# Later, just-in-time splitting of expert weights in the tile loop, with the matching weight waits on the Pool and Vector engines

A Trainium2 kernel in raw Bass, reviewed for correctness before it was run.

## The reference

~~~python
import numpy as np
import jax
import jax.numpy as jnp
def _softmax(x, axis=-1):
    return jax.nn.softmax(x, axis=axis)
def _gelu(x):
    return jax.nn.gelu(x, approximate=True)
def _silu(x):
    return jax.nn.silu(x)
def _sigmoid(x):
    return jax.nn.sigmoid(x)
def _layernorm(x, axis=-1, eps=1e-05):
    m = jnp.mean(x, axis=axis, keepdims=True)
    v = jnp.var(x, axis=axis, keepdims=True)
    return (x - m) / jnp.sqrt(v + eps)
def _scatter_add(tgt, idx, src, axis=0):
    return tgt.at[idx].add(src)
def _segment_sum(src, seg, n):
    return jax.ops.segment_sum(src, seg, n)
kernel_name = 'mk_adaln_ffn_d1_seqx_r4_f331c0'
def setup_inputs(seed: int=0):
    np.random.seed(seed)
    _w = jnp.asarray
    def _rec_inputs():
        import jax
        import jax.numpy as jnp
        _rk = jax.random.key(seed)
        x = -7.109e-05 + 0.9999 * jax.random.normal(jax.random.fold_in(_rk, 1), (16, 256, 256), jnp.float32)
        _lenS = 256 - jax.random.randint(jax.random.fold_in(_rk, 7), (16,), 0, max(1, 256 // 4) + 1, jnp.int32)
        _lenS2 = 256 - jax.random.randint(jax.random.fold_in(_rk, 8), (16,), 0, max(1, 256 // 4) + 1, jnp.int32)
        cond_1024 = 0.00386106 + 1.00199 * jax.random.normal(jax.random.fold_in(_rk, 11), (16, 256), jnp.float32)
        return (x, cond_1024)
    x, cond_1024 = _rec_inputs()
    def _L0_cond_setup():
        import jax, jax.numpy as jnp
        import numpy as np
        import math
        IN_F = 256
        OUT_F = 256
        B = 16
        L = 1024
        key = jax.random.key(seed)
        k1, k2, k3 = jax.random.split(key, 3)
        Efou = jax.random.normal(k1, (B, L, IN_F), dtype=jnp.float32)
        y = jax.random.normal(k2, (B, IN_F), dtype=jnp.float32)
        weight = jax.random.normal(k3, (1, OUT_F, IN_F, 1), dtype=jnp.float32)
        return {'Efou': Efou, 'y': y, 'weight': weight}
    _L0_cond_all = _L0_cond_setup()
    _L0_cond_in = {k: v for k, v in _L0_cond_all.items() if k in ('weight',)}
    del _L0_cond_all
    def _L0_ffn_setup():
        import jax, jax.numpy as jnp
        import numpy as np
        NUM_EXPERTS = 8
        TOP_K = 2
        key = jax.random.key(seed)
        ks = jax.random.split(key, 6)
        B, S, D, F = (2, 512, 256, 1024)
        E = NUM_EXPERTS
        sd = 1.0 / np.sqrt(D)
        sf = 1.0 / np.sqrt(F)
        return {'x': jax.random.normal(ks[0], (B, S, D), dtype=jnp.float32), 'gate_w': jax.random.normal(ks[1], (E, D), dtype=jnp.float32) * sd, 'w1': jax.random.uniform(ks[2], (F, E, D), dtype=jnp.float32, minval=-sd, maxval=sd), 'b1': jax.random.uniform(ks[3], (E, F), dtype=jnp.float32, minval=-sd, maxval=sd), 'w2': jax.random.uniform(ks[4], (D, E, F), dtype=jnp.float32, minval=-sf, maxval=sf), 'b2': jax.random.uniform(ks[5], (E, D), dtype=jnp.float32, minval=-sf, maxval=sf)}
    _L0_ffn_all = _L0_ffn_setup()
    _L0_ffn_in = {k: v for k, v in _L0_ffn_all.items() if k in ('gate_w', 'w1', 'b1', 'w2', 'b2')}
    del _L0_ffn_all
    return {'x': x, 'cond_1024': cond_1024, 'L0_cond_weight': _L0_cond_in['weight'], 'L0_ffn_gate_w': _L0_ffn_in['gate_w'], 'L0_ffn_w1': _L0_ffn_in['w1'], 'L0_ffn_b1': _L0_ffn_in['b1'], 'L0_ffn_w2': _L0_ffn_in['w2'], 'L0_ffn_b2': _L0_ffn_in['b2']}
def reference(x, cond_1024, L0_cond_weight, L0_ffn_gate_w, L0_ffn_w1, L0_ffn_b1, L0_ffn_w2, L0_ffn_b2):
    import jax
    import jax.numpy as jnp
    def _L0_cond_ref(Efou, y, weight):
        import jax, jax.numpy as jnp
        import numpy as np
        import math
        IN_F = 256
        OUT_F = 256
        B = 16
        L = 1024
        b, img_size, in_f = Efou.shape
        out_f = weight.shape[1]
        scale = 1.0 / math.sqrt(in_f)
        w = scale * weight[:, :, :, 0] * y[:, None, :]
        dnorm = jax.lax.rsqrt(jnp.sum(w * w, axis=2, keepdims=True) + 1e-08)
        w = w * dnorm
        E = Efou.reshape(b, in_f, img_size)
        x = jnp.einsum('boi,bil->bol', w, E)
        return x.reshape(b, img_size, out_f)
    def _L0_ffn_ref(x, gate_w, w1, b1, w2, b2):
        import jax, jax.numpy as jnp
        import numpy as np
        NUM_EXPERTS = 8
        TOP_K = 2
        logits = jnp.einsum('bsd,ed->bse', x, gate_w)
        probs = jax.nn.softmax(logits, axis=-1)
        topk_probs, topk_idx = jax.lax.top_k(probs, TOP_K)
        oh = jax.nn.one_hot(topk_idx, NUM_EXPERTS, dtype=x.dtype)
        h = jnp.einsum('bsd,fed,bske->bskf', x, w1, oh)
        h = h + jnp.take(b1, topk_idx, axis=0)
        h = jax.nn.gelu(h)
        y = jnp.einsum('bskf,def,bske->bskd', h, w2, oh)
        y = y + jnp.take(b2, topk_idx, axis=0)
        out = jnp.sum(y * topk_probs[..., None], axis=-2)
        return out
    x = x + _L0_ffn_ref(_L0_cond_ref(x, cond_1024, L0_cond_weight), L0_ffn_gate_w, L0_ffn_w1, L0_ffn_b1, L0_ffn_w2, L0_ffn_b2)
    return x
_drawn_inputs = setup_inputs
def setup_inputs(seed=0):
    import zlib
    import numpy as np
    out = dict(_drawn_inputs(seed))
    spreads = {}
    factors = {'L0_ffn_b1': 8.0, 'L0_ffn_b2': 6.725}
    for name, (base, spread) in spreads.items():
        noise = np.random.default_rng([zlib.crc32(name.encode()), seed]).standard_normal(out[name].shape)
        drawn = base * np.exp(spread * noise) if base else spread * noise
        out[name] = jnp.asarray(drawn.astype(out[name].dtype))
    for name, factor in factors.items():
        out[name] = (out[name] * factor).astype(out[name].dtype)
    return out
~~~

## The kernel before

This version passed the check below.

Parts that the change does not touch are left out, as marked.

~~~python
from contextlib import ExitStack
import concourse.bass as bass
from concourse import mybir
P = 128
ALU = mybir.AluOpType
ACT = mybir.ActivationFunctionType
AX = mybir.AxisListType
F32 = mybir.dt.float32
F16 = mybir.dt.float16
BF16 = mybir.dt.bfloat16
I32 = mybir.dt.int32
F16_MAX = 65504.0
VERY_LOW = -3.0e38
def moe_kernel(nc, x, x_t, y_t, cond_w_t, gate_w_t, w1, b1, w2, b2, out):
    B, S, D = x.shape
    E = gate_w_t.shape[2]
    F = w1.shape[3]
    IC = S // P
    DC = D // P
    FC = F // P
    T = B * S
    Q = T // P
    TOP = 2
    SUB = 2
    N = SUB * P
    TILES = (TOP * T + E * (N - 1)) // N
    SURE = TOP * T // N
    U = TILES * SUB
    UX = U + 2 * SUB
    ROW = D + E
    W1C = DC * F
    WC = W1C + FC * D
    PIECES = 4
    POOL_PIECES = 3
    GROUP = 4
    NG = B // GROUP
    PAIRS = B // 2
    POOL_PAIRS = 6
    BF = 512 // N
    BANKS = FC // BF
    GW = 32
    COND_SCALE = 1.0 / float(S) ** 0.5
    with ExitStack() as ctx:
        def sb(name, shape, dt):
            return ctx.enter_context(nc.sbuf_tensor(name, shape, dt))
        def sem(name):
            return ctx.enter_context(nc.semaphore(name))
# ... lines 48 to 51 left out
        HOTS = E // 2 * WC
        J = TOP * Q
        def hots(start, n):
            return w_hi[:, HOTS + J * start:HOTS + J * (start + n)].rearrange("p (j n) -> p j n", n=n)
        tokens_hot, lo_hot = hots(0, U), hots(U, P)
        stage = sb("stage", [P, PIECES, WC // PIECES], F32)
        x_rows = sb("x_rows", [P, 2, SUB, ROW], F32)
        x_hi = sb("x_hi", [P, DC, N], F16)
# ... lines 60 to 124 left out
        rows_dram = nc.dram_tensor("rows_dram", [T + N, ROW], F32, kind="Internal").ap()
        bank = [ctx.enter_context(nc.psum_tensor(f"bank{i}", [P, 512], F32)) for i in range(8)]
# ... lines 127 to 141 left out
        b2_in = sem("b2_in")
        w_in = [sem(f"w_in{i}") for i in range(PIECES)]
        gw_set = sem("gw_set")
        head_done = [sem(f"head_done{i}") for i in range(PIECES)]
        rest_done = [sem(f"rest_done{i}") for i in range(PIECES)]
        consts_ready = sem("consts_ready")
        pool_step = sem("pool_step")
# ... lines 149 to 190 left out
        FIRST = E - 1
        ROUNDS = (SURE - 1 - FIRST) // 2
        LAST = FIRST + 2 * ROUNDS
        LAST_ROUNDS = (TILES - LAST) // 2
        assert LAST + 2 * LAST_ROUNDS == TILES and LAST < SURE
        block = ctx.enter_context(nc.Block())
        def piece(t, e, i):
            width = WC // PIECES
            return t[:, e * WC + i * width:e * WC + (i + 1) * width]
        def rest_of(engine, ops, e, i):
            engine.wait_ge(head_done[i], e + 1)
            ops.tensor_tensor(piece(w_lo, e, i), stage[:, i, :], piece(w_hi, e, i),
                              ALU.subtract).then_inc(rest_done[i], 1)
        @block.sync
        def _(sp):
# ... lines 206 to 215 left out
            def load_w(e, k):
                src = (w1, w2)[k][e].rearrange("p a b -> p (a b)")
                n = PIECES // 2
                width = WC // PIECES
                for i in range(n):
                    if e > 0:
                        sp.wait_ge(rest_done[k * n + i], e)
                    sp.dma_start(stage[:, k * n + i, :],
                                 src[:, i * width:(i + 1) * width]).then_inc(w_in[k * n + i], 16)
# ... lines 225 to 248 left out
                    sp.wait_ge(consts_ready, 1)
                    for m in range(SUB):
                        pad = slice(T + m * P, T + (m + 1) * P)
                        sp.dma_start(rows_dram[pad, :], zero_row).then_inc(pad_stored, 16)
                        sp.dma_start(out[pad, :], zero_row[:, 0:D]).then_inc(pad_stored, 16)
                    sp.dma_start(b1_sb[:, :], b1).then_inc(b1_in, 16)
                if n == 3:
                    load_w(1, 0)
                if n >= 4:
                    init_out(n - 4)
            sp.wait_ge(gathered[0], 16 * SUB)
            load_w(1, 1)
            sp.dma_start(b2_sb[:, :], b2.partition_broadcast(P)).then_inc(b2_in, 16)
            for n in range(PAIRS - 4, PAIRS):
                init_out(n)
            for e in range(2, E):
                load_w(e, 0)
                load_w(e, 1)
        @block.gpsimd
        def _(pool):
            steps = [0]
            def step(ins):
                steps[0] += 1
                ins.then_inc(pool_step, 1)
                pool.wait_ge(pool_step, steps[0])
            pool.memset(gw[:, :, :], 0.0).then_inc(gw_set, 1)
            pool.memset(ident[:, :], 0.0)
            pool.memset(ones_bf[:, :], 1.0)
            pool.memset(ones[:, :], 1.0)
            pool.memset(not_first[:, :, :], 1.0)
            step(pool.memset(zero_row, 0.0))
            pool.iota(col[:, :], [[1, P]], base=0, channel_multiplier=0,
                      allow_small_or_imprecise_dtypes=True)
            pool.iota(col16[:, :], [[1, P]], base=0, channel_multiplier=0,
                      allow_small_or_imprecise_dtypes=True)
            for h in range(2):
                samples = slice(h * B // 2, (h + 1) * B // 2)
                pool.iota(payload[:, :].rearrange("p (c b) -> p c b", c=IC)[:, :, samples],
                          [[P, IC], [S, B // 2]], base=-T // 2 if h == 0 else 1,
                          channel_multiplier=1, allow_small_or_imprecise_dtypes=True)
            pool.iota(pad_row[:, :], [[0, TILES], [P, SUB]], base=T // 2, channel_multiplier=1,
                      allow_small_or_imprecise_dtypes=True)
            pool.iota(rows_of[:, U:UX], [[0, 2], [P, SUB]], base=T, channel_multiplier=1)
            pool.iota(rev[:, :], [[-1, E]], base=E, channel_multiplier=0,
                      allow_small_or_imprecise_dtypes=True)
            pool.memset(not_first[:, :, 0:1], 0.0)
            pool.affine_select(out=ident[:, :], in_=ident[:, :], compare_op=ALU.not_equal, fill=1.0,
                               base=0, pattern=[[-1, P]], channel_multiplier=1)
            step(pool.affine_select(out=before[:, :], in_=ones_bf[:, :], compare_op=ALU.is_gt,
                                    fill=0.0, base=0, pattern=[[1, P]], channel_multiplier=-1))
            pool.memset(gates[:, :, :, :], 0.0).then_inc(consts_ready, 1)
            pool.wait_ge(small_in, 48)
            def scale_pair(n):
                if n % 2 == 0:
                    pool.wait_ge(x_in[n // 2], 16 * IC)
                if n >= 2:
                    pool.wait_ge(cond_done, n - 1)
                for k in range(2):
                    b = 2 * n + k
                    last = pool.tensor_scalar(xs[:, n % 2, 1, k * D:(k + 1) * D],
                                              x_sb[:, 1, b, :], y_sb[:, 1, b:b + 1], 1.0,
                                              ALU.mult, ALU.mult)
                last.then_inc(pool_xs, 1)
            for n in range(4):
                scale_pair(n)
            rest_of(pool, pool, 0, 0)
            rest_of(pool, pool, 0, 1)
            scale_pair(4)
            scale_pair(5)
            for k in range(TOP):
                pool.wait_ge(gather_hots, k + 1)
                hot = tokens_hot[:, k * Q:(k + 1) * Q, :]
                pool.tensor_tensor(hot, hot, payload[:, :].unsqueeze(2).to_broadcast([P, Q, U]),
                                   ALU.mult).then_inc(token_hots, 1)
            rest_of(pool, pool, 0, 2)
            def pick_rows(to, t, s):
                pool.tensor_copy(to[:, s, :], rows_of[:, bass.ds(t * SUB, SUB)]).then_inc(picked, 1)
            def numbers(ap):
                return bass.IndirectOffsetOnAxis(ap=ap.bitcast(mybir.dt.uint32), axis=0)
            def gather(s):
                for m in range(SUB):
                    pool.indirect_dma_start(
                        out=x_rows[:, s, m, :], out_offset=None, in_=rows_dram,
                        in_offset=numbers(gather_at[:, s, m:m + 1])).then_inc(gathered[s], 16)
            def carry_wait():
                pool.sem_inc(pool_passed, 1)
            pool.wait_ge(tables_ready, 1)
            for s in range(2):
                pick_rows(gather_at, s, s)
            pool.wait_ge(rows_stored[0], 16 * IC * (PAIRS // 2))
            pool.wait_ge(rows_stored[1], 16 * IC * (PAIRS // 2))
            pool.wait_ge(pad_stored, 64)
            pool.wait_ge(picked, 2)
            for s in range(2):
                gather(s)
            for i in range(POOL_PIECES):
                rest_of(pool, pool, 1, i)
            def tile_step(t, s, r, expert=None):
                pick_rows(scatter_at, t, s)
                pool.wait_ge(gathered[s], 16 * SUB * (r + 1))
                pool.wait_ge(x_ready, t + 1)
                pick_rows(gather_at, t + 2, s)
                pool.wait_ge(picked, 2 * t + 4)
                carry_wait()
                gather(s)
                if expert is not None:
                    for i in range(POOL_PIECES):
                        rest_of(pool, pool, expert, i)
                pool.wait_ge(y_ready, t + 1)
                if isinstance(t, int) and t == 0:
                    pool.wait_ge(out_set, 16 * IC * PAIRS)
                if not (isinstance(t, int) and t == 0):
                    pool.wait_ge(added, 16 * SUB * t)
                carry_wait()
                for m in range(SUB):
                    pool.indirect_dma_start(
                        out=out, out_offset=numbers(scatter_at[:, s, m:m + 1]),
                        in_=y_out[:, s, m, :], in_offset=None, compute_op=ALU.add,
                    ).then_inc(added, 16)
            for t in range(FIRST):
                tile_step(t, t % 2, t // 2, t + 2 if t + 2 < E else None)
            with pool.Fori(0, ROUNDS) as r:
                for i in range(2):
                    tile_step(r * 2 + (FIRST + i), (FIRST + i) % 2, r + (FIRST + i) // 2)
            tiles = pool.value_load(used[0:1, 0:1], min_val=SURE, max_val=TILES)
            with pool.Fori(0, LAST_ROUNDS) as r:
                for i in range(2):
                    t = r * 2 + (LAST + i)
                    with pool.If(t < tiles):
                        tile_step(t, (LAST + i) % 2, r + (LAST + i) // 2)
                        pool.wait_ge(added, 16 * SUB * (t + 1))
        @block.scalar
        def _(act):
            act.wait_ge(norm_ready, 1)
            nc.scalar.activation(root[:, :, :], norm[:, :, :], ACT.Sqrt).then_inc(root_ready, 1)
            for h in range(2):
                act.wait_ge(gt_done, h + 1)
                nc.scalar.copy(gt_sb[:, h, :], ps_gt[h][:, :]).then_inc(gt_taken, 1)
            act.wait_ge(small_in, 48)
            def scale_pair(n):
                if n % 2 == 0:
                    act.wait_ge(x_in[n // 2], 16 * IC)
                if n >= 2:
                    act.wait_ge(cond_done, n - 1)
                for c in range(1 if n < POOL_PAIRS else IC):
                    for j in range(2):
                        b = 2 * n + j
                        last = nc.scalar.activation(xs[:, n % 2, c, j * D:(j + 1) * D],
                                                    x_sb[:, c, b, :], ACT.Copy,
                                                    scale=y_sb[:, c, b:b + 1])
                last.then_inc(act_xs, 1)
            scale_pair(0)
            scale_pair(1)
            act.wait_ge(shifted_ready, 1)
            nc.scalar.activation(probs[:, :, :], tmp[:, :, :], ACT.Exp).then_inc(exp_ready, 1)
            nc.scalar.activation(gelu_first[:, :], ones[:, 0:1], ACT.Gelu_apprx_tanh)
            g_v = g_all[:, :, :].rearrange("p (c b) e -> p c b e", c=IC)
            for n in range(PAIRS):
                k = n % 2
                pair = slice(2 * n, 2 * n + 2)
                if n + 2 < PAIRS:
                    scale_pair(n + 2)
                act.wait_ge(cond_done, n + 1)
                if n >= 2:
                    act.wait_ge(rows_stored[k], 16 * IC * (n // 2))
                for c in range(IC):
                    for j in range(2):
                        b = 2 * n + j
                        last = nc.scalar.activation(rows_out[:, k, c, j, 0:D],
                                                    ps_cond[k][c][:, j * D:(j + 1) * D],
                                                    ACT.Copy, scale=dn[:, c, b:b + 1])
                last.then_inc(cond_out, 1)
                if n == 0:
                    act.wait_ge(gates_ready, 1)
                nc.scalar.copy(rows_out[:, k, :, :, D:ROW], g_v[:, :, pair, :]).then_inc(gates_out, 1)
            act.wait_ge(b1_in, 16)
            act.wait_ge(tables_ready, 1)
            def gelu_tile(t):
                e = act.value_load(expert_of[0:1, bass.ds(t, 1)], min_val=0, max_val=E - 1)
                for f in range(FC):
                    j = f // BF
                    if f % BF == 0:
                        act.wait_ge(hidden, BANKS * t + j + 1)
                        if not (isinstance(t, int) and t < 1):
                            act.wait_ge(h_ready, BANKS * (t - 1) + j + 1)
                    part = slice(f % BF * N, (f % BF + 1) * N)
                    nc.scalar.activation(act_h[:, j, part], ps_h[j][:, part], ACT.Gelu_apprx_tanh,
                                         bias=b1_sb[:, bass.ds(e * FC + f, 1)]).then_inc(gelu_done, 1)
            gelu_tile(0)
            with act.Fori(1, LAST) as t:
                gelu_tile(t)
            tiles = act.value_load(used[0:1, 0:1], min_val=SURE, max_val=TILES)
            with act.Fori(LAST, TILES) as t:
                with act.If(t < tiles):
                    gelu_tile(t)
        @block.vector
        def _(dve):
            steps = [0]
            def step(ins):
                steps[0] += 1
                ins.then_inc(dve_step, 1)
                dve.wait_ge(dve_step, steps[0])
            v = nc.vector
            def over_e(ap):
                return ap.unsqueeze(2).to_broadcast([P, Q, E])
            dve.wait_ge(small_in, 48)
            v.tensor_tensor(cw_sq[:, :, :], cw[:, :, :], cw[:, :, :], ALU.mult)
            v.tensor_tensor(y_sq[:, :, :], y_sb[:, :, :], y_sb[:, :, :], ALU.mult).then_inc(sq_ready, 1)
            dve.wait_ge(norm_done, 1)
            v.tensor_scalar(norm[:, :, :], ps_norm, COND_SCALE * COND_SCALE, 1e-8,
                            ALU.mult, ALU.add).then_inc(norm_ready, 1)
            dve.wait_ge(root_ready, 1)
            step(v.reciprocal(dn[:, :, :], root[:, :, :]))
            step(v.tensor_tensor(newton[:, :, :], dn[:, :, :], dn[:, :, :], ALU.mult))
            step(v.tensor_tensor(newton[:, :, :], newton[:, :, :], norm[:, :, :], ALU.mult))
            step(v.tensor_scalar(newton[:, :, :], newton[:, :, :], -0.5 * COND_SCALE,
# ... lines 465 to 468 left out
            for h in range(2):
# ... lines 470 to 477 left out
                last.then_inc(yg_ready, 1)
            def head_of(e, i):
                dve.wait_ge(w_in[i], 16 * (e + 1))
                v.tensor_scalar(piece(w_hi, e, i), stage[:, i, :], F16_MAX, -F16_MAX,
                                ALU.min, ALU.max).then_inc(head_done[i], 1)
            dve.wait_ge(logits_done, 1)
            dn_q = dn[:, :, :].rearrange("p c b -> p (c b)")
            dve.wait_ge(consts_ready, 1)
            step(v.tensor_tensor(logits[:, :, :], ps_log.rearrange("p c (b e) -> p (c b) e", e=E),
                                 over_e(dn_q), ALU.mult))
            rev_q = rev[:, :].unsqueeze(1).to_broadcast([P, Q, E])
            step(v.tensor_reduce(top[:, :], logits[:, :, :], AX.X, ALU.max))
            v.tensor_tensor(tmp[:, :, :], logits[:, :, :], over_e(top[:, :]),
                            ALU.subtract).then_inc(shifted_ready, 1)
            step(v.tensor_tensor(first[:, :, :], logits[:, :, :], over_e(top[:, :]), ALU.is_equal))
            step(v.tensor_tensor(first[:, :, :], first[:, :, :], rev_q, ALU.mult))
            step(v.tensor_reduce(pick[:, :], first[:, :, :], AX.X, ALU.max))
            step(v.tensor_tensor(first[:, :, :], over_e(pick[:, :]), rev_q, ALU.is_equal))
            step(v.scalar_tensor_tensor(logits[:, :, :], first[:, :, :], VERY_LOW, logits[:, :, :],
                                        ALU.mult, ALU.add))
            step(v.tensor_reduce(top[:, :], logits[:, :, :], AX.X, ALU.max))
            step(v.tensor_tensor(second[:, :, :], logits[:, :, :], over_e(top[:, :]), ALU.is_equal))
            step(v.tensor_tensor(second[:, :, :], second[:, :, :], rev_q, ALU.mult))
            step(v.tensor_reduce(pick[:, :], second[:, :, :], AX.X, ALU.max))
            step(v.tensor_tensor(second[:, :, :], over_e(pick[:, :]), rev_q, ALU.is_equal))
            v.tensor_tensor(both[:, :, :].rearrange("p e q -> p q e"), first[:, :, :],
                            second[:, :, :], ALU.add).then_inc(both_ready, 1)
            dve.wait_ge(exp_ready, 1)
            step(v.tensor_reduce(total[:, :], probs[:, :, :], AX.X, ALU.add))
            step(v.reciprocal(total[:, :], total[:, :]))
            step(v.tensor_tensor(tmp[:, :, :], first[:, :, :], second[:, :, :], ALU.add))
            step(v.tensor_tensor(tmp[:, :, :], tmp[:, :, :], probs[:, :, :], ALU.mult))
            v.tensor_tensor(g_all[:, :, :], tmp[:, :, :], over_e(total[:, :]),
                            ALU.mult).then_inc(gates_ready, 1)
            head_of(0, 0)
            head_of(0, 1)
            dve.wait_ge(prefix_done, 1)
            count = ps_count.rearrange("p (e q) -> p e q", e=E)
            step(v.tensor_tensor_scan(upto[:, :, :].rearrange("p e q -> p (e q)"),
                                      not_first[:, :, :].rearrange("p e q -> p (e q)"),
                                      ps_count, 0.0, ALU.mult, ALU.add))
            step(v.tensor_scalar(count_i[:, :], upto[:, :, Q - 1], float(N - 1), None, ALU.add))
            step(v.tensor_scalar(count_i[:, :], count_i[:, :], N.bit_length() - 1, None,
                                 ALU.logical_shift_right))
            step(v.tensor_scalar(n_tiles[:, :], count_i[:, :], 1.0, None, ALU.max))
            step(v.tensor_tensor_scan(end_tile[:, :], ones[:, :], n_tiles[:, :], 0.0,
                                      ALU.mult, ALU.add))
            step(v.tensor_tensor(base[:, :], end_tile[:, :], n_tiles[:, :], ALU.subtract))
            step(v.tensor_tensor(slot_e[:, :, :], upto[:, :, :], count, ALU.subtract))
            step(v.tensor_tensor(slot_e[:, :, :], slot_e[:, :, :],
                                 ps_before.rearrange("p (e q) -> p e q", e=E), ALU.add))
            step(v.scalar_tensor_tensor(slot_e[:, :, :],
                                        base[:, :].unsqueeze(2).to_broadcast([P, E, Q]), float(N),
                                        slot_e[:, :, :], ALU.mult, ALU.add))
            slot_q = slot_e[:, :, :].rearrange("p e q -> p q e")
            for k, chosen in enumerate((first, second)):
                step(v.tensor_tensor(tmp[:, :, :], slot_q, chosen[:, :, :], ALU.mult))
                step(v.tensor_reduce(slots[:, k, :], tmp[:, :, :], AX.X, ALU.add))
            step(v.tensor_copy(slots_i[:, :], slots[:, :, :].rearrange("p k q -> p (k q)")))
            v.tensor_scalar(part_i[:, 0, :], slots_i[:, :], 7, None, ALU.logical_shift_right)
            step(v.tensor_scalar(part_i[:, 1, :], slots_i[:, :], P - 1, None, ALU.bitwise_and))
            step(v.tensor_copy(part_h[:, :, :], part_i[:, :, :]))
            for k in range(TOP):
                q = slice(k * Q, (k + 1) * Q)
                v.tensor_tensor(tokens_hot[:, q, :], col16[:, 0:U].unsqueeze(1).to_broadcast([P, Q, U]),
                                part_h[:, 0, q].unsqueeze(2).to_broadcast([P, Q, U]),
                                ALU.is_equal).then_inc(gather_hots, 1)
            for k in range(TOP):
                q = slice(k * Q, (k + 1) * Q)
                v.tensor_tensor(lo_hot[:, q, :], col16[:, :].unsqueeze(1).to_broadcast([P, Q, P]),
                                part_h[:, 1, q].unsqueeze(2).to_broadcast([P, Q, P]),
                                ALU.is_equal).then_inc(place_hots, 1)
            head_of(0, 2)
            head_of(0, 3)
            rest_of(dve, v, 0, 3)
            dve.wait_ge(slots_done, 1)
            step(v.scalar_tensor_tensor(empty[:, :], ps_rows, 0.0, pad_row[:, :],
                                        ALU.is_equal, ALU.mult))
            step(v.tensor_scalar(above[:, :], ps_rows, 0.0, -1.0, ALU.is_gt, ALU.mult))
            step(v.tensor_tensor(empty[:, :], empty[:, :], above[:, :], ALU.add))
            v.scalar_tensor_tensor(rows_of[:, 0:U], ps_rows, float(T // 2), empty[:, :],
                                   ALU.add, ALU.add)
            step(v.tensor_tensor(ended[:, :, :],
                                 end_tile[0:1, 0:E - 1].unsqueeze(1).to_broadcast([1, TILES + 1, E - 1]),
                                 col[0:1, 0:TILES + 1].unsqueeze(2).to_broadcast([1, TILES + 1, E - 1]),
                                 ALU.is_le))
            v.tensor_copy(used[:, :], end_tile[0:1, E - 1:E])
            step(v.tensor_reduce(expert_of_f[:, :], ended[:, :, :], AX.X, ALU.add))
            v.tensor_copy(expert_of[:, :], expert_of_f[:, :]).then_inc(tables_ready, 1)
            def split_x(t, s):
                e = dve.value_load(expert_of[0:1, bass.ds(t, 1)], min_val=0, max_val=E - 1)
                dve.wait_ge(turned, t + 1)
                if not (isinstance(t, int) and t < 1):
                    dve.wait_ge(hidden, BANKS * t)
                v.tensor_scalar(x_hi[:, :, :].rearrange("p c n -> p (c n)"), ps_xt, F16_MAX,
                                -F16_MAX, ALU.min, ALU.max).then_inc(x_head, 1)
                v.tensor_copy(gates[:, s, :, :], x_rows[:, s, :, bass.ds(D + e, 1)])
                if isinstance(t, int):
                    for i in range(PIECES):
                        dve.wait_ge(rest_done[i], min(t + 1, E))
                dve.wait_ge(x_head, t + 1)
                v.tensor_tensor(x_lo[:, :, :].rearrange("p c n -> p (c n)"), ps_xt,
                                x_hi[:, :, :].rearrange("p c n -> p (c n)"),
                                ALU.subtract).then_inc(x_ready, 1)
            def split_h(t, j):
                dve.wait_ge(gelu_done, FC * t + BF * (j + 1))
                if j == 0 and not (isinstance(t, int) and t < 1):
                    dve.wait_ge(down_done, t)
                f = slice(j * BF, (j + 1) * BF)
                a = act_h[:, j, :].rearrange("p (f n) -> p f n", n=N)
                v.tensor_scalar(h_hi[:, f, :], a, F16_MAX, -F16_MAX,
                                ALU.min, ALU.max).then_inc(h_head, 1)
                dve.wait_ge(h_head, BANKS * t + j + 1)
                v.tensor_tensor(h_lo[:, f, :], a, h_hi[:, f, :], ALU.subtract).then_inc(h_ready, 1)
            def finish_y(t, s):
                e = dve.value_load(expert_of[0:1, bass.ds(t, 1)], min_val=0, max_val=E - 1)
                dve.wait_ge(down_done, t + 1)
                if isinstance(t, int) and t == 0:
                    dve.wait_ge(b2_in, 16)
                for m in range(SUB):
                    v.tensor_tensor(y_sum[:, m, :], ps_y[m], b2_sb[:, bass.ds(e * D, D)],
                                    ALU.add).then_inc(y_taken, 1)
                if not (isinstance(t, int) and t < 2):
                    dve.wait_ge(added, 16 * SUB * (t - 1))
                dve.wait_ge(y_taken, SUB * (t + 1))
                for m in range(SUB):
                    last = v.tensor_scalar(y_out[:, s, m, :], y_sum[:, m, :], gates[:, s, m, 0:1],
                                           None, ALU.mult)
                last.then_inc(y_ready, 1)
            def tile_step(t, s, expert=None):
                for j in range(BANKS):
                    split_h(t, j)
                    if expert is not None:
                        head_of(expert, j)
                split_x(t + 1, 1 - s)
                if expert is not None:
                    rest_of(dve, v, expert, 3)
                finish_y(t, s)
            dve.wait_ge(tables_ready, 1)
            split_x(0, 0)
            for i in range(PIECES):
                head_of(1, i)
            rest_of(dve, v, 1, 3)
            for t in range(FIRST):
                tile_step(t, t % 2, t + 2 if t + 2 < E else None)
            with dve.Fori(0, ROUNDS) as r:
                for i in range(2):
                    tile_step(r * 2 + (FIRST + i), (FIRST + i) % 2)
            tiles = dve.value_load(used[0:1, 0:1], min_val=SURE, max_val=TILES)
            with dve.Fori(0, LAST_ROUNDS) as r:
                for i in range(2):
                    t = r * 2 + (LAST + i)
                    with dve.If(t < tiles):
                        tile_step(t, (LAST + i) % 2)
        @block.tensor
        def _(pe):
            mm = nc.tensor.matmul
            pe.wait_ge(sq_ready, 1)
            for o in range(IC):
                for c in range(IC):
                    last = mm(ps_norm[:, o, :], cw_sq[:, c, o * P:(o + 1) * P], y_sq[:, c, :],
                              start=(c == 0), stop=(c == IC - 1))
            last.then_inc(norm_done, 1)
            for h in range(2):
                for j in range(4):
                    n = 4 * h + j
                    if n % 2 == 0:
                        pe.wait_ge(xt_in[n // 2], 16 * DC)
                    for c in range(DC):
                        last = mm(ps_gt[h][GW * j:GW * (j + 1), :], gw[:, c, :],
                                  xt_sb[:, c, 2 * n:2 * n + 2, :].rearrange("p b i -> p (b i)"),
                                  start=(c == 0), stop=(c == DC - 1))
                last.then_inc(gt_done, 1)
                if h == 0:
                    pe.wait_ge(consts_ready, 1)
                else:
                    pe.wait_ge(norm_ready, 1)
                pe.wait_ge(gt_taken, h + 1)
                for k in range(4):
                    last = nc.tensor.transpose(bank[2 + h][:, k * P:(k + 1) * P],
                                               gt_sb[:, h, k * P:(k + 1) * P], ident[:, :])
                last.then_inc(g_done, 1)
            pe.wait_ge(yg_ready, 2)
            for o in range(IC):
                for c in range(IC):
                    last = mm(ps_log[:, o, :], cw[:, c, o * P:(o + 1) * P],
                              yg[:, c, :, :].rearrange("p b e -> p (b e)"),
                              start=(c == 0), stop=(c == IC - 1))
            last.then_inc(logits_done, 1)
            def cond_pair(n):
                pe.wait_ge(act_xs, n + 1)
                if n < POOL_PAIRS:
                    pe.wait_ge(pool_xs, n + 1)
                if n >= 2:
                    pe.wait_ge(cond_out, n - 1)
                for o in range(IC):
                    for c in range(IC):
                        last = mm(ps_cond[n % 2][o][:, :], cw[:, c, o * P:(o + 1) * P],
                                  xs[:, n % 2, c, :], start=(c == 0), stop=(c == IC - 1))
                last.then_inc(cond_done, 1)
            cond_pair(0)
            cond_pair(1)
            pe.wait_ge(both_ready, 1)
            pe.wait_ge(consts_ready, 1)
            both_f = both[:, :, :].rearrange("p e q -> p (e q)")
            mm(ps_before, before[:, :], both_f, start=True, stop=True)
            mm(ps_count, ones_bf[:, :], both_f, start=True, stop=True).then_inc(prefix_done, 1)
            for n in range(2, PAIRS):
                cond_pair(n)
            for j in range(J):
                if j % Q == 0:
                    pe.wait_ge(token_hots, j // Q + 1)
                    pe.wait_ge(place_hots, j // Q + 1)
                last = mm(ps_rows, lo_hot[:, j, :], tokens_hot[:, j, :], start=(j == 0),
                          stop=(j == J - 1))
            last.then_inc(slots_done, 1)
            pe.wait_ge(tables_ready, 1)
            def turn(t, s, r):
                pe.wait_ge(gathered[s], 16 * SUB * (r + 1))
                if not (isinstance(t, int) and t < 1):
                    pe.wait_ge(x_ready, t)
                for c in range(DC):
                    for m in range(SUB):
                        last = nc.tensor.transpose(ps_xt[:, c * N + m * P:c * N + (m + 1) * P],
                                                   x_rows[:, s, m, c * P:(c + 1) * P], ident[:, :])
                last.then_inc(turned, 1)
            def up(t):
                e = pe.value_load(expert_of[0:1, bass.ds(t, 1)], min_val=0, max_val=E - 1)
                pe.wait_ge(x_ready, t + 1)
                for f in range(FC):
                    j = f // BF
                    if f % BF == 0 and not (isinstance(t, int) and t < 1):
                        pe.wait_ge(gelu_done, FC * (t - 1) + BF * (j + 1))
                    to = ps_h[j][:, f % BF * N:(f % BF + 1) * N]
                    for c in range(DC):
                        at = bass.ds(e * WC + (c * F + f * P), P)
                        mm(to, w_hi[:, at], x_hi[:, c, :], start=(c == 0), stop=False)
                        mm(to, w_hi[:, at], x_lo[:, c, :], start=False, stop=False)
                        last = mm(to, w_lo[:, at], x_hi[:, c, :], start=False, stop=(c == DC - 1))
                    if f % BF == BF - 1:
                        last.then_inc(hidden, 1)
                return e
            def down(t, e):
# ... lines 721 to 732 left out
                last.then_inc(down_done, 1)
            def tile_step(t, s, r):
                e = up(t)
                turn(t + 1, 1 - s, r)
                down(t, e)
            turn(0, 0, 0)
            tile_step(0, 0, 0)
            with pe.Fori(0, (LAST - 1) // 2) as r:
                tile_step(r * 2 + 1, 1, r + 1)
                tile_step(r * 2 + 2, 0, r + 1)
            tiles = pe.value_load(used[0:1, 0:1], min_val=SURE, max_val=TILES)
            with pe.Fori((LAST - 1) // 2, (TILES - 1) // 2) as r:
                for i in range(2):
                    t = r * 2 + (1 + i)
                    with pe.If(t < tiles):
                        tile_step(t, 1 - i, r + 1)
def kernel(x, cond_1024, L0_cond_weight, L0_ffn_gate_w, L0_ffn_w1, L0_ffn_b1, L0_ffn_w2, L0_ffn_b2):
    import numpy as np
# ... lines 751 to 753 left out
    B, S, D = x.shape
    E, F = L0_ffn_b1.shape
# ... lines 756 to 769 left out
    for name, a in arrays.items():
        a = np.ascontiguousarray(a)
        ins[f"in_{name}"] = a
        aps.append(nc.dram_tensor(f"in_{name}", a.shape, mybir.dt.from_np(a.dtype),
                                  kind="ExternalInput").ap())
    out = nc.dram_tensor("out", (B * S + 2 * P, D), F32, kind="ExternalOutput").ap()
# ... lines 776 to 779 left out
~~~

## The change

The kernel splits each expert's fp32 weights into an fp16 head and rest while the first token tiles are being processed. The change takes expert 1's split out of the path before tile 0 and has tile t prepare expert t + 1 instead of t + 2, so the tile loop starts sooner. Tiles are sorted by expert, so a tile only needs the weights of its own expert. The wait in `split_x` therefore follows the expert number read at run time, and falls back to all E experts at the last unrolled step, before the runtime loops begin.

~~~diff
--- before.py
+++ after.py
@@ -340,10 +340,8 @@
             pool.wait_ge(pad_stored, 64)
             pool.wait_ge(picked, 2)
             for s in range(2):
                 gather(s)
-            for i in range(POOL_PIECES):
-                rest_of(pool, pool, 1, i)
             def tile_step(t, s, r, expert=None):
                 pick_rows(scatter_at, t, s)
                 pool.wait_ge(gathered[s], 16 * SUB * (r + 1))
                 pool.wait_ge(x_ready, t + 1)
@@ -365,9 +363,9 @@
                         out=out, out_offset=numbers(scatter_at[:, s, m:m + 1]),
                         in_=y_out[:, s, m, :], in_offset=None, compute_op=ALU.add,
                     ).then_inc(added, 16)
             for t in range(FIRST):
-                tile_step(t, t % 2, t // 2, t + 2 if t + 2 < E else None)
+                tile_step(t, t % 2, t // 2, t + 1)
             with pool.Fori(0, ROUNDS) as r:
                 for i in range(2):
                     tile_step(r * 2 + (FIRST + i), (FIRST + i) % 2, r + (FIRST + i) // 2)
             tiles = pool.value_load(used[0:1, 0:1], min_val=SURE, max_val=TILES)
@@ -573,9 +571,9 @@
                                 -F16_MAX, ALU.min, ALU.max).then_inc(x_head, 1)
                 v.tensor_copy(gates[:, s, :, :], x_rows[:, s, :, bass.ds(D + e, 1)])
                 if isinstance(t, int):
                     for i in range(PIECES):
-                        dve.wait_ge(rest_done[i], min(t + 1, E))
+                        dve.wait_ge(rest_done[i], e + 1 if t < E - 1 else E)
                 dve.wait_ge(x_head, t + 1)
                 v.tensor_tensor(x_lo[:, :, :].rearrange("p c n -> p (c n)"), ps_xt,
                                 x_hi[:, :, :].rearrange("p c n -> p (c n)"),
                                 ALU.subtract).then_inc(x_ready, 1)
@@ -614,13 +612,10 @@
                     rest_of(dve, v, expert, 3)
                 finish_y(t, s)
             dve.wait_ge(tables_ready, 1)
             split_x(0, 0)
-            for i in range(PIECES):
-                head_of(1, i)
-            rest_of(dve, v, 1, 3)
             for t in range(FIRST):
-                tile_step(t, t % 2, t + 2 if t + 2 < E else None)
+                tile_step(t, t % 2, t + 1)
             with dve.Fori(0, ROUNDS) as r:
                 for i in range(2):
                     tile_step(r * 2 + (FIRST + i), (FIRST + i) % 2)
             tiles = dve.value_load(used[0:1, 0:1], min_val=SURE, max_val=TILES)
~~~

## The check

The check is the build for the chip, then a run in the instruction-level simulator with its race detector on. The run must end, and the outputs must be finite and agree with the reference within bounds. The ways it can end:

A. it passes
B. a data race: two accesses to the same memory (SBUF, PSUM or DRAM) that nothing orders, a PSUM bank conflict among them
C. a semaphore race: a wait that different increments can meet, or an increment or clear that is not ordered with a wait and can change what the wait sees
D. deadlock or hang: instructions wait on each other for ever, whether the build finds the cycle, the simulator stops, or the run times out
E. NaN or inf turns up in an output or on the way
F. wrong values: finite, but they differ from the reference by more than the check allows
G. a read of memory that was never written or still holds another tile's data, or an access out of bounds
H. the build refuses the kernel: no space, an operand or instruction that the hardware rules do not allow, or a check of the builder such as low-precision accumulation
I. the chip stops the program with an error

## The review, before the run

Sizes: B=16, S=256, T=4096, E=8, N=256, TILES=39, SURE=32, FIRST=7, BANKS=PIECES=4, POOL_PIECES=3, WC=4096.

**Who increments `rest_done`.** Pieces 0 to 2 are incremented on Pool by `rest_of(pool, pool, expert, i)`. Piece 3 is incremented only on Vector: by `rest_of(dve, v, 0, 3)` before the loop, then once per unrolled tile by `rest_of(dve, v, expert, 3)`. Sync only waits on these semaphores.

**Order inside the Vector `tile_step` (least trusted).** The sequence is the four `split_h`/`head_of` pairs, then `split_x(t + 1, 1 - s)`, then `rest_of(dve, v, expert, 3)`, then `finish_y`. `split_x` waits on all four `rest_done` semaphores. Before the change, tile t prepared expert t + 2. On entry to `split_x(t + 1)`, experts 0 to t + 1 had finished piece 3, so the count was t + 2. The wait `min(t + 2, E)` was already met.

Now tile t prepares expert t + 1, and that increment still comes after `split_x`. The count of `rest_done[3]` on entry to `split_x(t + 1)` is only t + 1:

- `split_x(0)`: count 1, and expert_of[0] = 0, so the wait is 1. Met.
- `split_x(1)` to `split_x(6)`: counts 1 to 6, wait e + 1. These pass if e is at most t in `tile_step(t)`. With 8192 assignments over 8 experts, about four tiles per expert, e should be 0 or 1 here.
- `split_x(7)`, called from `tile_step(6, 0, 7)`: its own t is 7, so `t < E - 1` is false and the wait is E = 8. Piece 3 has been counted for experts 0 to 6, so the value is 7. The eighth increment is `rest_of(dve, v, 7, 3)`, the next call on the same in-order instruction stream.

Vector waits for an instruction queued behind its own wait. No other engine increments `rest_done[3]`. This does not depend on the data, since the last threshold is the constant E. Skewed routing with e = t + 1 would stop it even earlier.

**What follows.** `x_ready` never reaches 8 and `y_ready` never reaches 7. PE gets through `down(6)` and waits in `up(7)`. Pool finishes pieces 0 to 2 of expert 7, because all four `head_of(7, j)` ran before `split_x`, and then waits for `y_ready` 7. ACT waits on `hidden` for tile 7. Every engine with work left is stopped. The Trainium skill page "Debugging Trainium Hangs" lists an unsatisfiable set of semaphore waits as a first cause of a hang.

**Earlier tiles, for a fault before that point.**
- Pool in tile 0 waits on `head_done[i]` 2, which `head_of(1, i)` supplies inside tile 0 without needing Pool's later work. Safe.
- Sync: `load_w(1, 1)` needs `gathered[0]` 32 and `rest_done` 1. `load_w(2, 0)` needs `rest_done[0]` 2, supplied in tile 0. `out_set` does not depend on the moved work. No cycle.
- `stage` is refilled only after `rest_done[i]` reaches e, which follows both the head read and the rest read. Safe.
- `w_hi`/`w_lo`: PE reads expert e after `x_ready`, which follows the `rest_done` wait of e + 1. Vector writes expert t + 1 while PE reads an expert of at most t, so they are disjoint. Ordered.
- The one-hot tables share `w_hi` from expert 4 on. `head_of(4, ...)` now runs in tile 3, long after `slots_done`. Safe.
- A register-valued wait is already used, as in `pool.wait_ge(added, 16 * SUB * t)` with a loop t, so `e + 1` should build.
- Head and rest arithmetic, shapes, PSUM banks and DMA counts are unchanged.

Had `rest_of(dve, v, expert, 3)` stood before `split_x`, the count would be 8 at the last step and t + 2 at every other step, and all waits would be met.

Chances: A 2%, B 1%, C 1%, D 92%, E 0.5%, F 1%, G 0.5%, H 1.5%, I 0.5%.

Forecast: D.

## The result

The version deadlocked.

~~~text
DeadlockException: Deadlock detected!
simulate(): machine quiescent with 5 timeline(s) still parked — deadlock:
  core 0 I-1716: parked on SemWait { wait: SyncWait { sync_type: semaphore, id: 123, ant_name: Some("rest_done3"), wait_mode: sem_ge_imm, wait_value: Some(8), wait_reg: None }, receive_overhead_ns: 11 }
  core 0 I-4060: parked on SemWait { wait: SyncWait { sync_type: semaphore, id: 97, ant_name: Some("barrier_Pool_Activation_PE_DVE_SP_release"), wait_mode: sem_ge_imm, wait_value: Some(1), wait_reg: None }, receive_overhead_ns: 0 }
  core 0 I-4089: parked on SemWait { wait: SyncWait { sync_type: semaphore, id: 162, ant_name: Some("hidden"), wait_mode: sem_ge_reg, wait_value: None, wait_reg: Some("Activation_tmp_860") }, receive_overhead_ns: 4 }
  core 0 I-4198: parked on SemWait { wait: SyncWait { sync_type: semaphore, id: 161, ant_name: Some("x_ready"), wait_mode: sem_ge_reg, wait_value: None, wait_reg: Some("PE_tmp_2661") }, receive_overhead_ns: 12 }
  core 0 I-442: parked on SemWait { wait: SyncWait { sync_type: semaphore, id: 168, ant_name: Some("y_ready"), wait_mode: sem_ge_imm, wait_value: Some(7), wait_reg: None }, receive_overhead_ns: 8 }
  Core 0: DVE waits for an instruction of its own.
  The program has branches, so an instruction said to be still to come may never run.
  Core 0: DVE is stuck at I-1716 (EventSemaphore, just before kernel.py:577): rest_done3 (Sem123) is 7 and must be >= 8. DVE I-1719 (TensorTensor, kernel.py:202) would add 1, but comes 2 instructions after this wait, on the same engine.
  Core 0: ACT is stuck at I-4089 (FusedRegOps, just before kernel.py:433): hidden (Sem162) is 28 and must be >= 29. PE I-2712 (Matmult, kernel.py:711) adds 1 on each pass of its loop, and PE is stuck in that loop at I-4198; 15 more instructions would add to it.
  Core 0: PL is stuck at I-442 (EventSemaphore, just before kernel.py:362): y_ready (Sem168) is 6 and must be >= 7. DVE I-1741 (TensorScalarPtr, kernel.py:602) would add 1, but comes 11 instructions after I-1716, where DVE is stuck; 4 more instructions would add to it.
  Core 0: PE is stuck at I-4198 (FusedRegOps, just before kernel.py:709): x_ready (Sem161) is 7 and must be >= 8. DVE I-1717 (TensorTensor, kernel.py:577) would add 1, but comes 1 instruction after I-1716, where DVE is stuck; 4 more instructions would add to it.
  Core 0: SP is stuck at I-4060 (EventSemaphore, just after kernel.py:223): barrier_Pool_Activation_PE_DVE_SP_release (Sem97) is 0 and must be >= 1. PL I-4063 (EventSemaphore) would add 4, but comes 99 instructions after I-442, where PL is stuck.
~~~

## The repair

A later version passed the same check. Against the failing version:

~~~diff
--- before.py
+++ after.py
@@ -601,21 +601,21 @@
                 for m in range(SUB):
                     last = v.tensor_scalar(y_out[:, s, m, :], y_sum[:, m, :], gates[:, s, m, 0:1],
                                            None, ALU.mult)
                 last.then_inc(y_ready, 1)
             def tile_step(t, s, expert=None):
                 for j in range(BANKS):
                     split_h(t, j)
                     if expert is not None:
                         head_of(expert, j)
-                split_x(t + 1, 1 - s)
                 if expert is not None:
                     rest_of(dve, v, expert, 3)
+                split_x(t + 1, 1 - s)
                 finish_y(t, s)
             dve.wait_ge(tables_ready, 1)
             split_x(0, 0)
             for t in range(FIRST):
                 tile_step(t, t % 2, t + 1)
             with dve.Fori(0, ROUNDS) as r:
                 for i in range(2):
                     tile_step(r * 2 + (FIRST + i), (FIRST + i) % 2)
             tiles = dve.value_load(used[0:1, 0:1], min_val=SURE, max_val=TILES)
~~~

## Why

**The fault.** Two Vector lines in `tile_step` stand in an order that the change no longer allows: `split_x(t + 1, 1 - s)`, followed by `rest_of(dve, v, expert, 3)`. The first waits on every `rest_done[i]`. The second is the only thing in the loop that increments `rest_done[3]`, because Pool covers pieces 0 to 2 (`POOL_PIECES = 3`).

**Before the change.** Tile t prepared expert t + 2, and expert 1 was split ahead of the loop. On entry to `split_x(t + 1)`, piece 3 was done for experts 0 to t + 1, a count of t + 2. The wait `min(t + 1, E)`, with `split_x`'s own t one higher, asked for at most t + 2. The increment standing after the wait belonged to a later expert, so the order was harmless.

**After the change.** Tile t prepares expert t + 1, and the split of expert 1 ahead of the loop is gone. On entry to `split_x(t + 1)` the count is only t + 1.

The new threshold, `e + 1 if t < E - 1 else E`, kept this out of sight for six tiles. For `split_x(1)` to `split_x(6)` it asks for the run-time expert plus one, and those waits were met. For `split_x(7)`, called in tile 6, `7 < 7` is false and the threshold is 8. By then piece 3 has been counted once before the loop and once in each of tiles 0 to 5, which makes 7.

**The message.** In Vector's stream the waiter comes first: I-1716, `rest_done3` at 7 and needing 8. The holder, I-1719 at kernel.py:202, comes two instructions later on the same engine. Vector therefore waits for itself. The other engines follow:

- I-1717, which adds to `x_ready`, also lies behind the wait. PE stops at `x_ready` 7 of 8, in `up(7)`.
- PE has therefore given `hidden` 4 × 7 = 28 increments. ACT needs 29 for tile 7.
- `finish_y(6)` lies behind the wait as well. Pool stops at `y_ready` 6 of 7.
- Sync has issued its loads and is parked at the barrier, whose release needs Pool.

**The repair.** Its only change moves `rest_of(dve, v, expert, 3)` ahead of `split_x(t + 1, 1 - s)`. The count on entry becomes t + 2, which is 8 at tile 6.

The moved call waits only on `head_done[3]`, which `head_of(expert, 3)` has already supplied in the same stream. Pieces 0 to 2 come from Pool in tile t, ahead of its `y_ready` wait, so they do not depend on `split_x(t + 1)`.

This is a cure, not a silenced check. The waits and thresholds are untouched and still hold `x_ready` back until the weights are split. It also removes a dependence on the data: `ALU.max` with 1.0 gives each expert at least one tile, so tile t + 1 has an expert of at most t + 1, and `e + 1` is at most t + 2. The runtime loops pass no expert and are unaffected.

**Not settled.** Routing in which an early tile t + 1 already belongs to expert t + 1 would have stopped the failing version sooner, by the same count (not run). Whether the later split saves time is not shown.

## On a chip

The same wait would hang a chip: the increment lies behind the wait in Vector's own instruction stream and no other engine supplies it. This rests on the code and on the Trainium skill page "PSUM — Partial Sum Buffer", which says the Vector queue is strict FIFO; a run on a chip is not shown (not run).

## The review in hindsight

The forecast was right, in letter and in cause. The deciding step was to split `rest_done` by its incrementing engine, find that piece 3 belongs to Vector alone, and count it on entry to each `split_x` call: "Piece 3 has been counted for experts 0 to 6, so the value is 7." Setting that against the constant E at the last unrolled call showed that the hang does not depend on the routing.

The predicted stopping points match the tool: `rest_done3` at 7 of 8, `x_ready` at 7 of 8, `y_ready` at 6 of 7, and ACT on `hidden` for tile 7. The reordering it named as sufficient is the one the repair makes. No real flaw shows.

## What to carry to other kernels

When a change makes a loop produce something one trip later, count the semaphore again at every wait on it, trip by trip, and separately for each engine that increments it. Where the waiting engine is itself the only producer, every increment that the threshold counts must stand before the wait in its own code. A threshold read at run time can let early trips through and hide the shortage, so work out the last unrolled trip too, where the threshold may become a constant.
